# A change to a kernel

A Trainium2 kernel in raw Bass. Each change is traced through the code before it is run; then its result is given, and at the end why.

## The inputs

From the reference program:

~~~python
kernel_name = 'mk_conv_preact_d2_conv_nchw32_r2_99e93e'
_drawn_inputs = setup_inputs
def setup_inputs(seed: int=0):
    np.random.seed(seed)
    _w = jnp.asarray
    def _rec_inputs():
        import jax
        import jax.numpy as jnp
        _gk = jax.random.key(seed)
        x = -0.000125 + 0.9999 * jax.random.normal(jax.random.fold_in(_gk, 1), (16, 32, 128, 128), jnp.float32)
        return x
    x = _rec_inputs()
    def _L0_conv_setup():
        import jax, jax.numpy as jnp
        import numpy as np
        STRIDE = 1
        PADDING = 1
        key = jax.random.key(seed)
        k1, k2 = jax.random.split(key)
        x = jax.random.normal(k1, (16, 32, 128, 128), dtype=jnp.float32)
        weight = jax.random.normal(k2, (32, 32, 3, 3), dtype=jnp.float32) * 0.05
        threshold = jnp.array([0.04], dtype=jnp.float32)
        return {'x': x, 'weight': weight, 'threshold': threshold}
    _L0_conv_all = _L0_conv_setup()
    _L0_conv_in = {k: v for k, v in _L0_conv_all.items() if k in ('weight', 'threshold')}
    del _L0_conv_all
    def _L1_conv_setup():
        import jax, jax.numpy as jnp
        import numpy as np
        BS, CIN, COUT, H, W, K = (16, 32, 32, 112, 112, 5)
        key = jax.random.key(seed)
        k1, k2 = jax.random.split(key)
        img = jax.random.normal(k1, (BS, CIN, H, W), dtype=jnp.float32)
        kernel = jax.random.uniform(k2, (COUT, CIN, K, K), dtype=jnp.float32, minval=-0.1, maxval=0.1)
        bias = jnp.zeros((COUT,), dtype=jnp.float32)
        return {'img': img, 'kernel': kernel, 'bias': bias}
    _L1_conv_all = _L1_conv_setup()
    _L1_conv_in = {k: v for k, v in _L1_conv_all.items() if k in ('kernel', 'bias')}
    del _L1_conv_all
    return {'x': x, 'L0_conv_weight': _L0_conv_in['weight'], 'L0_conv_threshold': _L0_conv_in['threshold'], 'L1_conv_kernel': _L1_conv_in['kernel'], 'L1_conv_bias': _L1_conv_in['bias']}
def setup_inputs(seed=0):
    import zlib
    import numpy as np
    out = dict(_drawn_inputs(seed))
    spreads = {'L1_conv_bias': (0.0, 0.1)}
    factors = {}
    for name, (base, spread) in spreads.items():
        noise = np.random.default_rng([zlib.crc32(name.encode()), seed]).standard_normal(out[name].shape)
        drawn = base * np.exp(spread * noise) if base else spread * noise
        out[name] = jnp.asarray(drawn.astype(out[name].dtype))
    for name, factor in factors.items():
        out[name] = (out[name] * factor).astype(out[name].dtype)
    return out
~~~

## The kernel

This version passes the check below. Parts that the changes do not touch are left out, as marked.

~~~python
from contextlib import ExitStack
import concourse.bass as bass
import concourse.mybir as mybir
F32 = mybir.dt.float32
F16 = mybir.dt.float16
U32 = mybir.dt.uint32
ALU = mybir.AluOpType
ACT = mybir.ActivationFunctionType
AX = mybir.AxisListType
C = 32
Q = 4
P = Q * C
K3, K5 = 3, 5
GROUP = 2
EPS = 1e-5
BANKS = 4
LAG = 3
ALONE = 8
MEMBERS = Q * GROUP
T3, T5 = K3 * K3, K5 * K5
X3_BANK, X5_BANK = 0, 4
X_SLOTS, MID_SLOTS = 2, 5
XB_SLOTS, MB_SLOTS = 6, 3
PIECES = 2
PIX = 2.0 ** 7
WTOP = 2.0 ** 14
def two_blocks(nc, x, w3_dram, thr_dram, w5_dram, bias_dram, mix_dram, out):
    N, _, H, W = x.shape
    HALVES = 2 * N
    STEPS = HALVES + LAG
    PITCH = W + 4
    A = H // (2 * Q * Q)
    R3, R5 = A * Q + K3 - 1, A * Q + K5 - 1
    with ExitStack() as ctx:
        def sbuf(name, shape, dt=F32):
            return ctx.enter_context(nc.sbuf_tensor(name, shape, dt))
        def sem(name):
            return ctx.enter_context(nc.semaphore(name))
        mv_dram = nc.dram_tensor("mv_scratch", (N, P, 2, 2), F32, kind="Internal").ap()
        x_bands = sbuf("x_bands", [P, XB_SLOTS, R3, W])
        mid_bands = sbuf("mid_bands", [P, MB_SLOTS, R5, W])
        x_own = sbuf("x_own", [P, X_SLOTS, BANKS, A * W])
        mid = sbuf("mid", [P, MID_SLOTS, BANKS, A * W])
        conv_out = sbuf("conv_out", [P, BANKS, A * W])
        x3_hi = sbuf("x3_hi", [P, R3, PITCH], F16)
        x3_lo = sbuf("x3_lo", [P, R3, PITCH], F16)
        x5_hi = sbuf("x5_hi", [P, R5, PITCH], F16)
        x5_lo = sbuf("x5_lo", [P, R5, PITCH], F16)
        mix_in = sbuf("mix_in", [P, P + MEMBERS])
        mix, which = mix_in[:, 0:P], mix_in[:, P:P + MEMBERS]
# ... lines 51 to 58 left out
        sums = sbuf("sums", [P, 2, 2])
        gmean = sbuf("gmean", [P, 2])
        gvar = sbuf("gvar", [P, 2])
        root = sbuf("root", [P, 2])
        rinv = sbuf("rinv", [P, 2])
        newton = sbuf("newton", [P, 2])
        gscale = sbuf("gscale", [P, 2])
        nbias = sbuf("nbias", [P, 2])
        zeros = sbuf("zeros", [P, 2 * W])
        w3 = sbuf("w3", [P, T3, C])
        w5 = sbuf("w5", [P, T5, C])
        w3n = sbuf("w3n", [P, T3, C])
        s3_hi = sbuf("s3_hi", [P, T3, C], F16)
        s3_lo = sbuf("s3_lo", [P, T3, C], F16)
        s5_hi = sbuf("s5_hi", [P, T5, C], F16)
        s5_lo = sbuf("s5_lo", [P, T5, C], F16)
# ... lines 75 to 79 left out
        total = sbuf("total", [P, 2])
# ... lines 81 to 85 left out
        bound = sbuf("bound", [P, 2])
        power = sbuf("power", [P, 2])
        wfac = sbuf("wfac", [P, 2])
        unscale = sbuf("unscale", [P, 2])
        psum = ctx.enter_context(nc.psum_tensor("psum", [P, 8, A * W], F32))
        w3_loaded = sem("w3_loaded")
        thr_loaded = sem("thr_loaded")
        w_loaded = sem("w_loaded")
        w5_bounded = sem("w5_bounded")
        bias_loaded = sem("bias_loaded")
        w5_scaled = sem("w5_scaled")
        w5_hi_made = sem("w5_hi_made")
# ... lines 98 to 101 left out
        w5_split = sem("w5_split")
        x_bands_in = [sem(f"x_bands_in{n}") for n in range(XB_SLOTS)]
        mid_bands_in = [sem(f"mid_bands_in{n}") for n in range(MB_SLOTS)]
        x_own_in = [sem(f"x_own_in{n}") for n in range(X_SLOTS)]
# ... lines 106 to 124 left out
        hi3_done = sem("hi3_done")
# ... lines 126 to 133 left out
        scaled = sem("scaled")
# ... lines 135 to 146 left out
        def has3(s):
            return 0 <= s < HALVES
        def has5(s):
            return LAG <= s < HALVES + LAG
        def exchanged(s):
            if s == 2:
                return [("x", 2)]
            if not (LAG <= s < HALVES and s % 2):
                return []
            return [("mid", s // 2)] + ([("x", (s + 3) // 2)] if (s + 3) // 2 < N else [])
        EXCHANGES = [s for s in range(HALVES) if exchanged(s)]
        def exchange_number(s):
            return EXCHANGES.index(s) + 1
        LATE = HALVES - LAG - 1
        HALF_BANKS = BANKS // 2
        LAST = HALVES - 1
        LAST_GROUPS = (slice(HALF_BANKS, BANKS), slice(0, HALF_BANKS))
        def added_before(k, b):
            return BANKS * min(k, LATE) + HALF_BANKS * max(k - LATE, 0) + b
        def column(kind):
            return slice(0, 1) if kind == "x" else slice(1, 2)
        ROOTS = [("x", 0), ("x", 1), ("mid", 0)] + [stat for t in range(HALVES) for stat in exchanged(t)]
        MOVES = Q * Q + 2
        ON_SCALAR = range(1, LAG + 1)
        CLEARED = 4 + XB_SLOTS + 2 * MB_SLOTS
        def quad(q):
            return slice(q * C, (q + 1) * C)
        def own_rows(image, r, j):
            return image.rearrange("c (r i m j) w -> r j c (i m) w", r=2, i=BANKS, j=Q)[r, j]
        def as_rows(t, j, slot, banks=slice(0, BANKS)):
            return t[quad(j), slot, banks, :].rearrange("p i (m w) -> p (i m) w", w=W)
        def band(r, i, halo):
            first = A * Q * (BANKS * r + i) - halo
            return max(first, 0), min(first + A * Q + 2 * halo, H), max(-first, 0)
        def pad_rows(r, halo):
            return (0, slice(0, halo)) if r == 0 else (Q - 1, slice(A * Q + halo, A * Q + 2 * halo))
        def piece(h, i, j):
            first = A * i - (1 if j >= 2 and i else 0)
            last = A * (i + 1) + (1 if j < 2 and i + 1 < BANKS else 0)
            top = 2 + j + A * (first - A * i)
            return (mid_bands[quad(i), h % MB_SLOTS, top:top + A * (last - first - 1) + 1:A, :],
                    as_rows(mid, j, h % MID_SLOTS)[:, first:last, :])
        block = ctx.enter_context(nc.Block())
        @block.sync
        def _(sp):
            def load_own(h):
                for j in range(Q):
                    sp.dma_start(as_rows(x_own, j, h % X_SLOTS), own_rows(x[h // 2], h % 2, j),
                                 ).then_inc(x_own_in[h % X_SLOTS], 16)
            def store_out(k, banks, quads=range(Q)):
                for j in quads:
                    sp.dma_start(own_rows(out[k // 2], k % 2, j)[:, A * banks.start:A * banks.stop, :],
                                 as_rows(mid, j, k % MID_SLOTS, banks)).then_inc(out_stored[k % MID_SLOTS], 16)
            def load_bands(h):
                for i in range(Q):
                    y0, y1, at = band(h % 2, i, 1)
                    sp.dma_start(x_bands[quad(i), h % XB_SLOTS, at:at + y1 - y0, :], x[h // 2][:, y0:y1, :],
                                 ).then_inc(x_bands_in[h % XB_SLOTS], 16)
            def move_mid(h):
                sp.wait_ge(mid_made, PIECES * (h + 1))
                for i in range(Q):
                    for j in range(Q):
                        to, rows = piece(h, i, j)
                        sp.dma_start(to, rows).then_inc(mid_bands_in[h % MB_SLOTS], 16)
            def move_edges(n, source, to):
                sp.wait_ge(mid_made, PIECES * (2 * n + source + 1))
                for e in range(2):
                    if source < to:
                        sp.dma_start(mid_bands[quad(0), (2 * n + 1) % MB_SLOTS, e, :],
                                     mid[quad(2 + e), 2 * n % MID_SLOTS, BANKS - 1, (A - 1) * W:A * W],
                                     ).then_inc(mid_bands_in[(2 * n + 1) % MB_SLOTS], 16)
                    else:
                        sp.dma_start(mid_bands[quad(Q - 1), 2 * n % MB_SLOTS, 2 + A * Q + e, :],
                                     mid[quad(e), (2 * n + 1) % MID_SLOTS, 0, 0:W],
                                     ).then_inc(mid_bands_in[2 * n % MB_SLOTS], 16)
            for q in range(Q // 2):
                sp.dma_start(w3[quad(q), :, :], w3_dram.rearrange("i a b o -> i (a b) o")).then_inc(w3_loaded, 16)
            load_bands(0)
            load_bands(1)
            load_bands(2)
            for q in range(Q):
                sp.dma_start(w5[quad(q), :, :], w5_dram.rearrange("i a b o -> i (a b) o")).then_inc(w_loaded, 16)
            load_bands(3)
            load_own(0)
            load_own(1)
            sp.wait_ge(mid_made, PIECES)
            load_own(2)
            move_mid(0)
            move_edges(0, 1, 0)
            load_bands(4)
            load_own(3)
            move_edges(0, 0, 1)
            load_bands(5)
            move_mid(2)
            load_bands(6)
            load_bands(7)
            sp.wait_ge(a5_whole, 1)
            load_own(LAG + 1)
            move_edges(1, 1, 0)
            move_edges(1, 0, 1)
            move_mid(LAG)
            load_own(LAG + 2)
            load_bands(8)
            for s in range(LAG + 1, STEPS + 1):
                if has5(s - 1):
                    k = s - 1 - LAG
                    if k < LATE:
                        sp.wait_ge(out_added, BANKS * (k + 1))
                        store_out(k, slice(0, BANKS))
                    elif k == LAST:
                        for g, banks in enumerate(LAST_GROUPS):
                            sp.wait_ge(last_out, g + 1)
                            store_out(k, banks, range(Q // 2))
                    else:
                        sp.wait_ge(late_added, k - LATE + 1)
                        store_out(k, slice(HALF_BANKS, BANKS))
                        sp.wait_ge(out_added, added_before(k, HALF_BANKS))
                        store_out(k, slice(0, HALF_BANKS))
                if has3(s + XB_SLOTS - 1):
                    sp.wait_ge(norm1, s + 1)
                    load_bands(s + XB_SLOTS - 1)
                if has3(s):
                    if s % 2:
                        move_edges(s // 2, 1, 0)
                        move_edges(s // 2, 0, 1)
                    move_mid(s)
                    if has3(s + X_SLOTS):
                        load_own(s + X_SLOTS)
            for n in range(MID_SLOTS):
                sp.wait_ge(out_stored[n], 16 * Q * sum(1 if k < LATE else 2 for k in range(n, HALVES, MID_SLOTS)))
        @block.gpsimd
        def _(pool):
            for t in (x3_hi, x3_lo, x5_hi, x5_lo):
                nc.gpsimd.memset(t[:, :, 0:2], 0.0)
                nc.gpsimd.memset(t[:, :, PITCH - 2:PITCH], 0.0).then_inc(zeroed, 1)
            cleared = 4
            for n in range(XB_SLOTS):
                pool.wait_ge(zeroed, cleared)
                q, at = pad_rows(n % 2, 1)
                nc.gpsimd.memset(x_bands[quad(q), n, at, :], 0.0).then_inc(zeroed, 1)
                cleared += 1
            for n in range(MB_SLOTS):
                for r in range(2):
                    pool.wait_ge(zeroed, cleared)
                    q, at = pad_rows(r, 2)
                    nc.gpsimd.memset(mid_bands[quad(q), n, at, :], 0.0).then_inc(zeroed, 1)
                    cleared += 1
            pool.wait_ge(zeroed, CLEARED)
            pool.wait_ge(mid_made, PIECES * 2)
            for i in range(Q):
                for j in range(Q):
                    to, rows = piece(1, i, j)
                    pool.dma_start(to, rows).then_inc(mid1_moved, 16)
                if i == 1:
                    pool.wait_ge(w5_bounded, 1)
                    nc.gpsimd.tensor_scalar(w5[:, :, :], w5[:, :, :], wfac[:, 1:2], None, ALU.mult).then_inc(w5_scaled, 1)
                elif i == 2:
                    pool.wait_ge(w5_hi_made, 1)
                    nc.gpsimd.tensor_tensor(s5_lo[:, :, :], w5[:, :, :], s5_hi[:, :, :], ALU.subtract).then_inc(w5_split, 1)
            def add_out(k, b):
                pool.wait_ge(conv5_out, added_before(k, b + 1))
                m = mid[:, k % MID_SLOTS, b, :]
                nc.gpsimd.tensor_tensor(m, m, conv_out[:, b, :], ALU.add).then_inc(out_added, 1)
            for k in range(LAST):
                for b in range(BANKS if k < LATE else HALF_BANKS):
                    add_out(k, b)
                if k == LATE + 1:
                    pool.wait_ge(bias_loaded, 16 * Q)
                    pool.wait_ge(norm2, HALVES)
                    m = mid[:, LAST % MID_SLOTS, :, :]
                    nc.gpsimd.tensor_scalar(m, m, bias[:, 0:1], None, ALU.add).then_inc(bias_added, 1)
        @block.scalar
        def _(act):
            def take_root(stat):
                act.wait_ge(var_ready, ROOTS.index(stat) + 1)
                at = column(stat[0])
                nc.scalar.activation(root[:, at], gvar[:, at], ACT.Sqrt).then_inc(root_ready, 1)
            def high3(h):
                act.wait_ge(norm1, h + 1)
                if h:
                    act.wait_ge(high3_whole, h)
                nc.scalar.activation(x3_hi[:, :, 2:2 + W], x_bands[:, h % XB_SLOTS, :, :], ACT.Copy).then_inc(hi3_done, 1)
                act.drain().then_inc(x3_hi_go, 1)
            def high3_first():
                act.wait_ge(scale_known, 1)
                act.wait_ge(zeroed, CLEARED)
                nc.scalar.activation(x3_hi[:, :, 2:2 + W], x_bands[:, 0, :, :], ACT.Identity,
                                     bias=nbias[:, 0:1], scale=gscale[:, 0:1]).then_inc(act_scaled, 1)
                act.wait_ge(act_scaled, 1)
                q, at = pad_rows(0, 1)
                nc.scalar.activation(x3_hi[quad(q), at, 2:2 + W], zeros[quad(q), 0:W].rearrange("p (a w) -> p a w", w=W),
                                     ACT.Copy).then_inc(hi3_done, 1)
                act.drain().then_inc(x3_hi_go, 1)
            def high5_first():
                nonlocal by_scalar
                by_scalar += 1
                act.wait_ge(scale_known, 3)
                act.wait_ge(mid_bands_in[0], 16 * MOVES)
                nc.scalar.activation(x5_hi[:, :, 2:2 + W], mid_bands[:, 0, :, :], ACT.Identity,
                                     bias=nbias[:, 1:2], scale=gscale[:, 1:2]).then_inc(act_scaled, 1)
                act.wait_ge(act_scaled, by_scalar)
                q, at = pad_rows(0, 2)
                nc.scalar.activation(x5_hi[quad(q), at, 2:2 + W], zeros[quad(q), :].rearrange("p (a w) -> p a w", w=W),
                                     ACT.Copy).then_inc(hi5_done, 1)
            def high_w5():
                act.wait_ge(w5_scaled, 1)
                nc.scalar.activation(s5_hi[:, :, :], w5[:, :, :], ACT.Copy).then_inc(w5_hi_made, 1)
            def high5(k):
                act.wait_ge(norm2, k + 1)
                if k:
                    act.wait_ge(a5_whole, k)
                nc.scalar.activation(x5_hi[:, :, 2:2 + W], mid_bands[:, k % MB_SLOTS, :, :], ACT.Copy).then_inc(hi5_done, 1)
            def scale_by(which, v):
                nonlocal by_scalar
                by_scalar += 1
                at = slice(which, which + 1)
                nc.scalar.activation(v, v, ACT.Identity, bias=nbias[:, at], scale=gscale[:, at]).then_inc(act_scaled, 1)
                act.wait_ge(act_scaled, by_scalar)
            def normalize3(h):
                act.wait_ge(scale_known, 1 if h < 2 else 2)
                act.wait_ge(x_bands_in[h % XB_SLOTS], 16 * Q * (h // XB_SLOTS + 1))
                act.wait_ge(bn_x, BANKS * (h + 1))
                scale_by(0, x_bands[:, h % XB_SLOTS, :, :])
                q, at = pad_rows(h % 2, 1)
                nc.scalar.activation(x_bands[quad(q), h % XB_SLOTS, at, :],
                                     zeros[quad(q), 0:W].rearrange("p (a w) -> p a w", w=W), ACT.Copy).then_inc(norm1, 1)
            def normalize5(k):
                n = k % MB_SLOTS
                act.wait_ge(scale_known, 3 + k // 2)
                act.wait_ge(mid_bands_in[n], 16 * (MOVES * (k // MB_SLOTS + 1) - (Q * Q if n == 1 else 0)))
                if k == 1:
                    act.wait_ge(mid1_moved, 16 * Q * Q)
                scale_by(1, mid_bands[:, n, :, :])
                q, at = pad_rows(k % 2, 2)
                nc.scalar.activation(mid_bands[quad(q), n, at, :],
                                     zeros[quad(q), :].rearrange("p (a w) -> p a w", w=W), ACT.Copy).then_inc(norm2, 1)
            def take_conv5(k, b):
                if k == 0 and b == 0:
                    act.wait_ge(bias_loaded, 16 * Q)
                act.wait_ge(b5_whole, k + 1)
                if k:
                    act.wait_ge(out_added, added_before(k - 1, b + 1))
                nc.scalar.activation(conv_out[:, b, :], psum[:, X5_BANK + b, :], ACT.Identity,
                                     bias=bias[:, 0:1], scale=unscale[:, 1:2]).then_inc(conv5_out, 1)
            def spread_stats(s):
                e = exchange_number(s)
                act.wait_ge(mv_ready, e)
                act.dma_start(mv_dram[e - 1], mv[:, :, :]).then_inc(mv_out, 16)
            def gather_stats(s):
                e = exchange_number(s)
                act.wait_ge(mv_out, 16 * e)
                act.dma_start(every_mv[:, :, :, :].rearrange("p q k v -> p (q k v)"),
                              mv_dram[e - 1:e].rearrange("a q k v -> a (q k v)").to_broadcast([P, 4 * P]),
                              ).then_inc(mv_in, 16)
            act.dma_start(thr[:, :], thr_dram.rearrange("(a o) -> a o", a=1).to_broadcast([P, 1])).then_inc(thr_loaded, 16)
            for q in range(Q // 2, Q):
                act.dma_start(w3[quad(q), :, :], w3_dram.rearrange("i a b o -> i (a b) o")).then_inc(w3_loaded, 16)
            act.dma_start(mix_in[:, :], mix_dram).then_inc(mix_loaded, 16)
            for q in range(Q):
                act.dma_start(bias[quad(q), :], bias_dram.rearrange("(o a) -> o a", a=1)).then_inc(bias_loaded, 16)
            by_scalar = 1
            act.wait_ge(zeros_set, 1)
# ... lines 409 to 412 left out
            for s in range(STEPS + 1):
                gathered = exchanged(s - 1)
                if has5(s - 1) and s <= LAST + LAG:
                    k = s - 1 - LAG
                    for b in range(BANKS if k < LATE else HALF_BANKS):
                        take_conv5(k, b)
                if LATE + LAG < s <= LAST + LAG:
                    act.wait_ge(late_out, s - LATE - LAG)
                if s == LAG:
                    act.wait_ge(w5_split, 1)
                if has5(s):
                    act.drain().then_inc(x5_hi_go, 1)
                if s == LAG:
                    spread_stats(s - 1)
                if gathered:
                    gather_stats(s - 1)
                    for stat in gathered:
                        take_root(stat)
                if s == 0:
                    high3(1)
                    take_root(("x", 1))
                    normalize3(2)
                elif s == 1:
                    high3(2)
                    normalize3(3)
                elif s == 2:
                    high3(3)
                    high_w5()
                    take_root(("mid", 0))
                    high5_first()
                else:
                    if has5(s + 1):
                        normalize5(s + 1 - LAG)
                    if has3(s + 1):
                        high3(s + 1)
                    if has5(s + 1):
                        high5(s + 1 - LAG)
                if exchanged(s) and s >= LAG:
                    spread_stats(s)
            for g, banks in enumerate(LAST_GROUPS):
                act.wait_ge(last_out, g + 1)
                for j in range(Q // 2, Q):
                    act.dma_start(own_rows(out[LAST // 2], LAST % 2, j)[:, A * banks.start:A * banks.stop, :],
                                  as_rows(mid, j, LAST % MID_SLOTS, banks)).then_inc(out_stored[LAST % MID_SLOTS], 16)
        @block.vector
        def _(dve):
# ... lines 459 to 464 left out
            def own_step(ins):
                steps_w[0] += 1
                ins.then_inc(wchain, 1)
                dve.wait_ge(wchain, steps_w[0])
            def stat_step(ins):
                steps_g[0] += 1
                ins.then_inc(gstep, 1)
                dve.wait_ge(gstep, steps_g[0])
            def over_partitions(to, src):
                n = src.shape[1]
                own_step(nc.vector.tensor_copy(across[:, 0:n, :], src.unsqueeze(2).to_broadcast([P, n, C])))
                own_step(nc.vector.transpose(turned[:, 0:n, :].rearrange("p n c -> p (n c)"),
                                             across[:, 0:n, :].rearrange("p n c -> p (n c)")))
                own_step(nc.vector.tensor_reduce(to, turned[:, 0:n, :], AX.X, ALU.add))
            def largest(w, n):
                own_step(nc.vector.tensor_reduce(bound[:, n:n + 1], w[:, :, :].rearrange("p t o -> p (t o)"), AX.X,
                                                 ALU.max, apply_absolute_value=True))
            def power_of_two(n):
                at = slice(n, n + 1)
                own_step(nc.vector.tensor_scalar(power[:, at], total[:, at], 2.0 ** -100, None, ALU.max))
                own_step(nc.vector.tensor_scalar(power[:, at].bitcast(U32), power[:, at].bitcast(U32), 0x7F800000, None,
                                                 ALU.bitwise_and))
                own_step(nc.vector.reciprocal(wfac[:, at], power[:, at]))
                own_step(nc.vector.tensor_scalar(wfac[:, at], wfac[:, at], WTOP, None, ALU.mult))
            def undo_power(n):
                at = slice(n, n + 1)
                nc.vector.tensor_scalar(unscale[:, at], power[:, at], 1.0 / (WTOP * PIX), None, ALU.mult)
            def split_w3():
                own_step(nc.vector.tensor_scalar(w3n[:, :, :], w3n[:, :, :], wfac[:, 0:1], None, ALU.mult))
                own_step(nc.vector.tensor_copy(s3_hi[:, :, :], w3n[:, :, :]))
                nc.vector.tensor_tensor(s3_lo[:, :, :], w3n[:, :, :], s3_hi[:, :, :], ALU.subtract).then_inc(w3_go, 1)
            def setup3():
                dve.wait_ge(w3_loaded, 16 * Q)
# ... lines 498 to 513 left out
                undo_power(0)
            def stats_in(h, banks):
                dve.wait_ge(x_bands_in[h % XB_SLOTS], 16 * Q * (h // XB_SLOTS + 1))
                for b in banks:
                    rows = x_bands[:, h % XB_SLOTS, 1 + A * b:1 + A * (b + 1), :]
                    nc.vector.bn_stats(bn_in[:, h // 2 % 2, h % 2, b, :], rows.rearrange("p a w -> p (a w)")).then_inc(bn_x, 1)
            def aggregate(kind, n, told=None):
                if kind == "x":
                    dve.wait_ge(bn_x, BANKS * 2 * (n + 1))
                    src = bn_in[:, n % 2, :, :, :]
                else:
                    dve.wait_ge(bn_mid, BANKS * 2 * (n + 1))
                    src = bn_out[:, :, :, :]
                ins = nc.vector.bn_aggr(mv[:, 0 if kind == "x" else 1, :], src.rearrange("p r b k -> p (r b k)"))
                if told is not None:
                    ins.then_inc(told, 1)
            def set_apart(kind, n):
                at = 0 if kind == "x" else 1
                dve.wait_ge(bn_x if kind == "x" else bn_mid, BANKS * 2 * (n + 1))
                src = bn_in[:, n % 2, :, :, :] if kind == "x" else bn_out[:, :, :, :]
                stat_step(nc.vector.bn_aggr(mv[:, at, :], src.rearrange("p r b k -> p (r b k)")))
                dve.wait_ge(mix_loaded, 16)
                for v in range(2):
                    nc.vector.tensor_scalar(apart[:, v, :], which, mv[:, at, v:v + 1], None, ALU.mult).then_inc(apart_go, 1)
            def combine(stat):
                at = column(stat[0])
                dve.wait_ge(members_mixed, ROOTS.index(stat) + 1)
                stat_step(nc.vector.tensor_copy(members[:, :, :].rearrange("p v r -> p (v r)"), psum[:, X5_BANK, 0:2 * MEMBERS]))
                nc.vector.scalar_tensor_tensor(product[:, 0, 0:MEMBERS], members[:, 1, :], 1.0, ones[:, 0:MEMBERS],
                                               ALU.mult, ALU.mult, accum_out=sums[:, 0, at])
                stat_step(nc.vector.scalar_tensor_tensor(product[:, 1, 0:MEMBERS], members[:, 0, :], 1.0, ones[:, 0:MEMBERS],
                                                         ALU.mult, ALU.mult, accum_out=gmean[:, at]))
                stat_step(nc.vector.tensor_scalar(deviation[:, 0:MEMBERS], members[:, 0, :], float(MEMBERS), gmean[:, at],
                                                  ALU.mult, ALU.subtract))
                stat_step(nc.vector.scalar_tensor_tensor(product[:, 0, 0:MEMBERS], deviation[:, 0:MEMBERS], 1.0 / MEMBERS,
                                                         deviation[:, 0:MEMBERS], ALU.mult, ALU.mult,
                                                         accum_out=sums[:, 1, at]))
                nc.vector.scalar_tensor_tensor(gvar[:, at], sums[:, 0, at], EPS, sums[:, 1, at],
                                               ALU.add, ALU.add).then_inc(var_ready, 1)
            def group_stats(stat):
                at = column(stat[0])
                means, variances = every_mv[:, :, at.start, 0], every_mv[:, :, at.start, 1]
                nc.vector.scalar_tensor_tensor(product[:, 0, :], variances, 1.0, mix, ALU.mult, ALU.mult,
                                               accum_out=sums[:, 0, at])
                stat_step(nc.vector.scalar_tensor_tensor(product[:, 1, :], means, 1.0, mix, ALU.mult, ALU.mult,
                                                         accum_out=gmean[:, at]))
                stat_step(nc.vector.scalar_tensor_tensor(deviation[:, :], means, gmean[:, at], mix,
                                                         ALU.subtract, ALU.mult))
                stat_step(nc.vector.scalar_tensor_tensor(product[:, 0, :], deviation[:, :], float(Q * GROUP), deviation[:, :],
                                                         ALU.mult, ALU.mult, accum_out=sums[:, 1, at]))
                nc.vector.scalar_tensor_tensor(gvar[:, at], sums[:, 0, at], EPS, sums[:, 1, at],
                                               ALU.add, ALU.add).then_inc(var_ready, 1)
            def scale_of(stat):
                at = column(stat[0])
                dve.wait_ge(root_ready, ROOTS.index(stat) + 1)
                stat_step(nc.vector.reciprocal(rinv[:, at], root[:, at]))
                stat_step(nc.vector.tensor_tensor(newton[:, at], gvar[:, at], rinv[:, at], ALU.mult))
                stat_step(nc.vector.tensor_tensor(newton[:, at], newton[:, at], rinv[:, at], ALU.mult))
                stat_step(nc.vector.tensor_scalar(newton[:, at], newton[:, at], -0.5, 1.5, ALU.mult, ALU.add))
                stat_step(nc.vector.scalar_tensor_tensor(gscale[:, at], rinv[:, at], PIX, newton[:, at],
                                                         ALU.mult, ALU.mult))
                if stat[0] == "mid" or stat[1] < 2:
                    nc.vector.scalar_tensor_tensor(nbias[:, at], gmean[:, at], -1.0, gscale[:, at],
                                                   ALU.mult, ALU.mult).then_inc(scale_known, 1)
            def normalize3(h):
                dve.wait_ge(x_bands_in[h % XB_SLOTS], 16 * Q * (h // XB_SLOTS + 1))
                if h == 0:
                    dve.wait_ge(hi3_done, 1)
                v = x_bands[:, h % XB_SLOTS, :, :]
                nc.vector.tensor_scalar(v, v, gmean[:, 0:1], gscale[:, 0:1], ALU.subtract, ALU.mult).then_inc(scaled, 1)
                dve.wait_ge(scaled, h + 1 - (len(ON_SCALAR) if h else 0))
                q, at = pad_rows(h % 2, 1)
                pad = x_bands[quad(q), h % XB_SLOTS, at, :]
                if h:
                    nc.vector.memset(pad, 0.0).then_inc(norm1, 1)
                else:
                    nc.vector.memset(pad, 0.0).then_inc(first_cleared, 1)
                    dve.wait_ge(first_cleared, 1)
                    nc.vector.drain().then_inc(norm1, 1)
            def normalize5_first():
                dve.wait_ge(mid_bands_in[0], 16 * MOVES)
                dve.wait_ge(hi5_done, 1)
                v = mid_bands[:, 0, :, :]
                nc.vector.tensor_scalar(v, v, gmean[:, 1:2], gscale[:, 1:2], ALU.subtract, ALU.mult).then_inc(mid_scaled, 1)
                dve.wait_ge(mid_scaled, 1)
                q, at = pad_rows(0, 2)
                nc.vector.memset(mid_bands[quad(q), 0, at, :], 0.0).then_inc(first_cleared, 1)
                dve.wait_ge(first_cleared, 2)
                nc.vector.drain().then_inc(norm2, 1)
            def low3(h):
                dve.wait_ge(hi3_done, h + 1)
                if h:
                    dve.wait_ge(c3_whole, h)
                nc.vector.tensor_tensor(x3_lo[:, :, 2:2 + W], x_bands[:, h % XB_SLOTS, :, :], x3_hi[:, :, 2:2 + W],
                                        ALU.subtract).then_inc(x3_lo_go, 1)
            def low5(k):
                dve.wait_ge(hi5_done, k + 1)
                if k:
                    dve.wait_ge(b5_whole, k)
                nc.vector.tensor_tensor(x5_lo[:, :, 2:2 + W], mid_bands[:, k % MB_SLOTS, :, :], x5_hi[:, :, 2:2 + W],
                                        ALU.subtract).then_inc(x5_lo_go, 1)
            def take_conv3(h):
                if h >= MID_SLOTS:
                    dve.wait_ge(out_stored[h % MID_SLOTS], 16 * Q * (h // MID_SLOTS))
                dve.wait_ge(x_own_in[h % X_SLOTS], 16 * Q * (h // X_SLOTS + 1))
                dve.wait_ge(c3_whole, h + 1)
                each = BANKS // PIECES
                for p in range(PIECES):
                    at = slice(each * p, each * (p + 1))
                    nc.vector.scalar_tensor_tensor(mid[:, h % MID_SLOTS, at, :],
                                                   psum[:, X3_BANK + at.start:X3_BANK + at.stop, :], unscale[:, 0:1],
                                                   x_own[:, h % X_SLOTS, at, :], ALU.mult, ALU.add).then_inc(mid_made, 1)
                dve.drain().then_inc(bank3_go, 1)
            def stats_out(h):
                for b in range(BANKS):
                    dve.wait_ge(mid_made, PIECES * h + b * PIECES // BANKS + 1)
                    nc.vector.bn_stats(bn_out[:, h % 2, b, :], mid[:, h % MID_SLOTS, b, :]).then_inc(bn_mid, 1)
            def take_late(k):
                dve.wait_ge(b5_whole, k + 1)
                if k == LATE:
                    dve.wait_ge(bias_loaded, 16 * Q)
                    dve.wait_ge(out_added, BANKS * LATE)
                else:
                    dve.wait_ge(late_added, k - LATE)
                at = slice(HALF_BANKS, BANKS)
                nc.vector.tensor_scalar(conv_out[:, at, :], psum[:, X5_BANK + at.start:X5_BANK + at.stop, :],
                                        unscale[:, 1:2], bias[:, 0:1], ALU.mult, ALU.add).then_inc(late_out, 1)
            def add_late(k):
                dve.wait_ge(late_out, k - LATE + 1)
                m = mid[:, k % MID_SLOTS, HALF_BANKS:BANKS, :]
                nc.vector.tensor_tensor(m, m, conv_out[:, HALF_BANKS:BANKS, :], ALU.add).then_inc(late_added, 1)
            setup3()
            stats_in(0, range(BANKS))
            stats_in(1, range(BANKS))
            set_apart("x", 0)
            dve.drain().then_inc(bank3_go, 1)
            combine(("x", 0))
            scale_of(("x", 0))
            stats_in(2, range(BANKS))
            dve.wait_ge(zeroed, CLEARED)
            normalize3(0)
            low3(0)
            stats_in(3, range(BANKS))
            set_apart("x", 1)
            dve.wait_ge(w_loaded, 16 * Q)
            largest(w5, 1)
            take_conv3(0)
            low3(1)
            combine(("x", 1))
            scale_of(("x", 1))
            stats_out(0)
            take_conv3(1)
            low3(2)
            over_partitions(total[:, 1:2], bound[:, 1:2])
            power_of_two(1)
            undo_power(1)
            nc.vector.drain().then_inc(w5_bounded, 1)
            stats_out(1)
            set_apart("mid", 0)
            take_conv3(2)
            combine(("mid", 0))
            scale_of(("mid", 0))
            low3(LAG)
            normalize5_first()
            low5(0)
            stats_in(4, range(BANKS))
            stats_in(5, range(BANKS))
            aggregate("x", 2, mv_ready)
            stats_out(2)
            stats_in(2 * LAG, range(BANKS))
            stats_in(2 * LAG + 1, range(BANKS))
            dve.wait_ge(mv_in, 16)
            group_stats(("x", 2))
            scale_of(("x", 2))
            normalize3(LAG + 1)
# ... lines 689 to 693 left out
            for s in range(LAG + 1, STEPS):
# ... lines 695 to 708 left out
                if s % 2:
                    for h in (s + 3, s + 4):
                        if has3(h):
                            stats_in(h, range(BANKS))
                if has3(s):
                    take_conv3(s)
# ... lines 715 to 723 left out
            for at in LAST_GROUPS:
                m = mid[:, LAST % MID_SLOTS, at, :]
                nc.vector.scalar_tensor_tensor(m, psum[:, X5_BANK + at.start:X5_BANK + at.stop, :], unscale[:, 1:2], m,
                                               ALU.mult, ALU.add).then_inc(last_out, 1)
        @block.tensor
        def _(pe):
            def columns(k, part=slice(None)):
                for dx in sorted(range(k), key=lambda d: abs(d - k // 2))[part]:
                    x0 = 2 - k // 2 + dx
                    yield dx, x0, max(0, 2 - x0), min(W, W + 2 - x0)
            def pairs(w, src, k, bank, start=False, every=None, part=slice(None)):
                for dx, x0, c0, c1 in columns(k, part):
                    for dy in range(1, k):
# ... lines 737 to 749 left out
            def singles(w, src, k, bank):
                for dx, x0, c0, c1 in columns(k):
                    for i in range(Q):
                        for j in range(Q):
                            dy = 0 if j % 2 == 0 else k - 1
                            at = dx * k + k - 1 - dy
                            ins = nc.tensor.matmul(
                                psum[quad(j), bank + i, :].rearrange("p (a w) -> p a w", a=A)[:, :, c0:c1], w[quad(i), at, :],
                                src[quad(i), j + dy:j + dy + A * (A - 1) + 1:A, x0 + c0:x0 + c1],
                                start=False, stop=True, skip_group_check=True, tile_position=(i * C, j * C))
                return ins
            def pairs3_high():
                pe.wait_ge(bank3_go, 1)
                pe.wait_ge(x3_hi_go, 1)
                pairs(s3_hi, x3_hi, K3, X3_BANK, start=True, every=x3_hi_go)
                pairs(s3_lo, x3_hi, K3, X3_BANK, every=bank3_go)
            def pairs3_low():
                pe.wait_ge(x3_lo_go, 1)
                pairs(s3_hi, x3_lo, K3, X3_BANK, every=x3_lo_go)
            def singles3():
                singles(s3_hi, x3_hi, K3, X3_BANK)
                singles(s3_lo, x3_hi, K3, X3_BANK).then_inc(high3_whole, 1)
                singles(s3_hi, x3_lo, K3, X3_BANK).then_inc(c3_whole, 1)
            def singles5():
                pe.wait_ge(x5_lo_go, 1)
                singles(s5_hi, x5_lo, K5, X5_BANK)
                singles(s5_hi, x5_hi, K5, X5_BANK)
                singles(s5_lo, x5_hi, K5, X5_BANK).then_inc(a5_whole, 1)
            def pairs5_low():
                pairs(s5_hi, x5_lo, K5, X5_BANK, every=x5_lo_go).then_inc(b5_whole, 1)
            def mix_members(stat):
                pe.wait_ge(apart_go, 2 * (ROOTS.index(stat) + 1))
                nc.tensor.matmul(psum[:, X5_BANK, 0:2 * MEMBERS], mix, apart[:, :, :].rearrange("p v r -> p (v r)"),
                                 start=True, stop=True).then_inc(members_mixed, 1)
            def keep_warm(n):
                for _ in range(n):
                    nc.tensor.matmul(psum[:, X5_BANK + 3, :], warm[:, 0:P], warm[:, :], start=True, stop=True)
# ... lines 787 to 853 left out
_INS = ["x", "L0_conv_weight", "L0_conv_threshold", "L1_conv_kernel", "L1_conv_bias"]
def kernel(**inputs):
# ... lines 856 to 860 left out
    for name in _INS:
# ... lines 862 to 865 left out
        args.append(nc.dram_tensor(name + "_dram", a.shape, mybir.dt.from_np(a.dtype), kind="ExternalInput").ap())
# ... lines 867 to 869 left out
    which = (member[:, None] == np.arange(MEMBERS)[None, :]).astype(np.float32)
    mix = np.ascontiguousarray(np.concatenate([mix, which], axis=1))
    arrays["mix_dram"] = mix
    args.append(nc.dram_tensor("mix_dram", mix.shape, F32, kind="ExternalInput").ap())
    shape = arrays["x_dram"].shape
    args.append(nc.dram_tensor("out_dram", shape, F32, kind="ExternalOutput").ap())
# ... lines 876 to 878 left out
~~~

## The check

Each version is built for the chip and then run in the instruction-level simulator with its race detector on. The run must end, and the outputs must be finite and agree with the reference within bounds. A version can fail by a data race, a semaphore race, a deadlock, NaN or inf, wrong values, a read of memory that it has not written, or a refusal by the build. The simulator fills memory that was never written with NaN and refuses most reads of bytes that still belong to an earlier tile.

## Change 1, to the kernel above

~~~diff
--- before.py
+++ after.py
@@ -21,6 +21,7 @@
 X3_BANK, X5_BANK = 0, 4
 X_SLOTS, MID_SLOTS = 2, 5
 XB_SLOTS, MB_SLOTS = 6, 3
+SPARE = 4
 PIECES = 2
 PIX = 2.0 ** 7
 WTOP = 2.0 ** 14
@@ -189,16 +190,20 @@
         block = ctx.enter_context(nc.Block())
         @block.sync
         def _(sp):
-            def load_own(h):
+            def load_own(h, behind=None, count=0):
                 for j in range(Q):
+                    if behind is not None and j == 1:
+                        sp.wait_ge(behind, 16 * count)
                     sp.dma_start(as_rows(x_own, j, h % X_SLOTS), own_rows(x[h // 2], h % 2, j),
                                  ).then_inc(x_own_in[h % X_SLOTS], 16)
             def store_out(k, banks, quads=range(Q)):
                 for j in quads:
                     sp.dma_start(own_rows(out[k // 2], k % 2, j)[:, A * banks.start:A * banks.stop, :],
                                  as_rows(mid, j, k % MID_SLOTS, banks)).then_inc(out_stored[k % MID_SLOTS], 16)
-            def load_bands(h):
+            def load_bands(h, behind=None, count=0):
                 for i in range(Q):
+                    if behind is not None and i == 1:
+                        sp.wait_ge(behind, 16 * count)
                     y0, y1, at = band(h % 2, i, 1)
                     sp.dma_start(x_bands[quad(i), h % XB_SLOTS, at:at + y1 - y0, :], x[h // 2][:, y0:y1, :],
                                  ).then_inc(x_bands_in[h % XB_SLOTS], 16)
@@ -222,24 +227,24 @@
             for q in range(Q // 2):
                 sp.dma_start(w3[quad(q), :, :], w3_dram.rearrange("i a b o -> i (a b) o")).then_inc(w3_loaded, 16)
             load_bands(0)
-            load_bands(1)
-            load_bands(2)
+            load_bands(1, x_bands_in[0], Q)
             for q in range(Q):
                 sp.dma_start(w5[quad(q), :, :], w5_dram.rearrange("i a b o -> i (a b) o")).then_inc(w_loaded, 16)
-            load_bands(3)
-            load_own(0)
-            load_own(1)
+            load_bands(2, x_bands_in[1], Q)
+            load_bands(3, x_bands_in[2], Q)
+            load_own(0, x_bands_in[3], Q)
+            load_own(1, x_own_in[0], Q)
             sp.wait_ge(mid_made, PIECES)
-            load_own(2)
+            load_own(2, x_own_in[1], Q)
             move_mid(0)
             move_edges(0, 1, 0)
-            load_bands(4)
-            load_own(3)
+            load_bands(4, mid_bands_in[0], MOVES)
+            load_own(3, x_bands_in[4], Q)
             move_edges(0, 0, 1)
-            load_bands(5)
+            load_bands(5, x_own_in[1], 2 * Q)
             move_mid(2)
-            load_bands(6)
-            load_bands(7)
+            load_bands(6, mid_bands_in[2], Q * Q)
+            load_bands(7, x_bands_in[0], 2 * Q)
             sp.wait_ge(a5_whole, 1)
             load_own(LAG + 1)
             move_edges(1, 1, 0)
@@ -292,17 +297,15 @@
                     nc.gpsimd.memset(mid_bands[quad(q), n, at, :], 0.0).then_inc(zeroed, 1)
                     cleared += 1
             pool.wait_ge(zeroed, CLEARED)
+            pool.wait_ge(w5_bounded, 1)
+            nc.gpsimd.tensor_scalar(w5[:, :, :], w5[:, :, :], wfac[:, 1:2], None, ALU.mult).then_inc(w5_scaled, 1)
+            pool.wait_ge(w5_hi_made, 1)
+            nc.gpsimd.tensor_tensor(s5_lo[:, :, :], w5[:, :, :], s5_hi[:, :, :], ALU.subtract).then_inc(w5_split, 1)
             pool.wait_ge(mid_made, PIECES * 2)
             for i in range(Q):
                 for j in range(Q):
                     to, rows = piece(1, i, j)
                     pool.dma_start(to, rows).then_inc(mid1_moved, 16)
-                if i == 1:
-                    pool.wait_ge(w5_bounded, 1)
-                    nc.gpsimd.tensor_scalar(w5[:, :, :], w5[:, :, :], wfac[:, 1:2], None, ALU.mult).then_inc(w5_scaled, 1)
-                elif i == 2:
-                    pool.wait_ge(w5_hi_made, 1)
-                    nc.gpsimd.tensor_tensor(s5_lo[:, :, :], w5[:, :, :], s5_hi[:, :, :], ALU.subtract).then_inc(w5_split, 1)
             def add_out(k, b):
                 pool.wait_ge(conv5_out, added_before(k, b + 1))
                 m = mid[:, k % MID_SLOTS, b, :]
@@ -430,6 +433,7 @@
                         take_root(stat)
                 if s == 0:
                     high3(1)
+                    high_w5()
                     take_root(("x", 1))
                     normalize3(2)
                 elif s == 1:
@@ -437,7 +441,6 @@
                     normalize3(3)
                 elif s == 2:
                     high3(3)
-                    high_w5()
                     take_root(("mid", 0))
                     high5_first()
                 else:
@@ -577,13 +580,11 @@
                                                    ALU.mult, ALU.mult).then_inc(scale_known, 1)
             def normalize3(h):
                 dve.wait_ge(x_bands_in[h % XB_SLOTS], 16 * Q * (h // XB_SLOTS + 1))
-                if h == 0:
-                    dve.wait_ge(hi3_done, 1)
-                v = x_bands[:, h % XB_SLOTS, :, :]
-                nc.vector.tensor_scalar(v, v, gmean[:, 0:1], gscale[:, 0:1], ALU.subtract, ALU.mult).then_inc(scaled, 1)
+                v = x_bands[:, h % XB_SLOTS if h else SPARE, :, :]
+                nc.vector.tensor_scalar(v, x_bands[:, h % XB_SLOTS, :, :], gmean[:, 0:1], gscale[:, 0:1], ALU.subtract, ALU.mult).then_inc(scaled, 1)
                 dve.wait_ge(scaled, h + 1 - (len(ON_SCALAR) if h else 0))
                 q, at = pad_rows(h % 2, 1)
-                pad = x_bands[quad(q), h % XB_SLOTS, at, :]
+                pad = x_bands[quad(q), h % XB_SLOTS if h else SPARE, at, :]
                 if h:
                     nc.vector.memset(pad, 0.0).then_inc(norm1, 1)
                 else:
@@ -604,7 +605,7 @@
                 dve.wait_ge(hi3_done, h + 1)
                 if h:
                     dve.wait_ge(c3_whole, h)
-                nc.vector.tensor_tensor(x3_lo[:, :, 2:2 + W], x_bands[:, h % XB_SLOTS, :, :], x3_hi[:, :, 2:2 + W],
+                nc.vector.tensor_tensor(x3_lo[:, :, 2:2 + W], x_bands[:, h % XB_SLOTS if h else SPARE, :, :], x3_hi[:, :, 2:2 + W],
                                         ALU.subtract).then_inc(x3_lo_go, 1)
             def low5(k):
                 dve.wait_ge(hi5_done, k + 1)
@@ -646,17 +647,21 @@
             stats_in(0, range(BANKS))
             stats_in(1, range(BANKS))
             set_apart("x", 0)
+            dve.wait_ge(w_loaded, 16 * Q)
+            largest(w5, 1)
             dve.drain().then_inc(bank3_go, 1)
             combine(("x", 0))
             scale_of(("x", 0))
-            stats_in(2, range(BANKS))
             dve.wait_ge(zeroed, CLEARED)
             normalize3(0)
+            over_partitions(total[:, 1:2], bound[:, 1:2])
+            power_of_two(1)
+            undo_power(1)
             low3(0)
+            nc.vector.drain().then_inc(w5_bounded, 1)
+            stats_in(2, range(BANKS))
             stats_in(3, range(BANKS))
             set_apart("x", 1)
-            dve.wait_ge(w_loaded, 16 * Q)
-            largest(w5, 1)
             take_conv3(0)
             low3(1)
             combine(("x", 1))
@@ -664,10 +669,6 @@
             stats_out(0)
             take_conv3(1)
             low3(2)
-            over_partitions(total[:, 1:2], bound[:, 1:2])
-            power_of_two(1)
-            undo_power(1)
-            nc.vector.drain().then_inc(w5_bounded, 1)
             stats_out(1)
             set_apart("mid", 0)
             take_conv3(2)
~~~

### Trace

1. Hunks in order.
 - `SPARE = 4` names a slot of `x_bands` (`XB_SLOTS` = 6).
 - `load_own` and `load_bands` get an optional wait on the sync queue after their first DMA.
 - The sync prologue passes such waits on `x_bands_in`, `x_own_in` and `mid_bands_in`, and issues the `w5` loads before bands 2.
 - The gpsimd `w5` scaling and the `s5_lo` subtraction move ahead of the `piece(1, i, j)` moves.
 - The scalar `high_w5()` moves from s = 2 to s = 0.
 - The vector `normalize3(0)` writes slot 4 instead of slot 0 and loses its `hi3_done` wait; `low3(0)` reads slot 4.
 - The vector prologue moves `largest(w5, 1)`, `over_partitions`, `power_of_two(1)`, `undo_power(1)`, the `w5_bounded` drain and `stats_in(2)`.

2. Sync waits, first part. With Q = 4, each full load adds 64. `load_bands(1, x_bands_in[0], Q)` waits for 64, which band 0 supplied. Bands 2 wait for `x_bands_in[1]` at 64, bands 3 for `x_bands_in[2]` at 64, own 0 for `x_bands_in[3]` at 64 and own 1 for `x_own_in[0]` at 64. Each count is the complete sum of DMAs already issued on that semaphore, so neither a partial completion nor another transfer can fill it. None depends on a compute engine.

3. Sync waits, second part.
 - After `mid_made` reaches 2, own 2 waits for `x_own_in[1]` at 64 (own 1).
 - `move_mid(0)` puts 16 DMAs on `mid_bands_in[0]` and `move_edges(0, 1, 0)` puts 2. `load_bands(4, ..., MOVES)` waits for 16*18 = 288, exactly their sum.
 - Own 3 waits for `x_bands_in[4]` at 64.
 - Band 5 waits for `x_own_in[1]` at 128: own 1 and own 3.
 - Band 6 waits for `mid_bands_in[2]` at 256: the 16 DMAs of `move_mid(2)`. The edges for half 2 come only with `move_edges(1, 1, 0)`, later on this queue.
 - Band 7 waits for `x_bands_in[0]` at 128: bands 0 and 6.

 Every total is already issued ahead of its wait, so no wait starves.

4. Could the sync queue now hold back something that its own wait needs? The compute-dependent waits there, up to `load_own(LAG + 1)`, are `mid_made` 2, 4 and 6, and `a5_whole`. `take_conv3(0)` needs own 0 and bands 0, and `take_conv3(1)` needs own 1 and bands 1. All are issued before the first `mid_made` wait. `take_conv3(2)` needs own 2 and bands 2, issued before `move_mid(2)`. No loop is closed.

5. Who owns slot 4 when `normalize3(0)` writes it? Gpsimd clears its pad row, `pad_rows(0, 1)`, and vector waits for `zeroed` at `CLEARED` just before `normalize3(0)`. The next writer is `load_bands(4)`, behind `sp.wait_ge(mid_made, PIECES)`. `mid_made` reaches 2 only in `take_conv3(0)`, which follows `low3(0)` and waits for `c3_whole`. `c3_whole` needs the PE products with `x3_lo`, for which PE waits on `x3_lo_go`, incremented by `low3(0)` itself. The last slot-4 reader is therefore complete before band 4 overwrites it.

6. Contents of slot 4. The scale reads all 18 rows of slot 0: loaded rows, plus quad 0's row 0, cleared by gpsimd. The result is waited through `scaled` at 1. The memset covers `pad_rows(0, 1)` in `SPARE`, waited through `first_cleared` at 1, before `low3(0)` reads. The vector page warns that its DRAIN gap does not protect a same-engine read; here these two semaphore waits protect it. When band 4 arrives (an even half, at = 1), quad 0's row 0 is left at zero, and `pad_rows(4 % 2, 1)` names that same row for its later clearing.

7. What did the deleted `hi3_done` wait protect? It stopped the in-place write of slot 0 while scalar read it in `high3_first`. Both engines now only read slot 0. `low3(0)` keeps `dve.wait_ge(hi3_done, h + 1)`, so `x3_hi` is complete for the subtraction. Slot 0 is next overwritten by band 6, after `mid_made` has shown conv 0 finished; that covers scalar's read through `x3_hi_go` and PE, and vector's read through its own waits. Quad 0's row 0 in slot 0 remains zero from gpsimd, as band 6 needs.

8. Does freeing vector make `norm1` ambiguous? The visible wait in `high3(1)` is for 2. It needs vector's increment for half 0 and scalar's for half 1; scalar's `normalize3(2)` stands after that wait in its program, so it cannot replace vector's. The wait for 3 follows scalar's half 2 increment. The initial scalar calls (lines 409 to 412) are left out. No printed line waits for `norm1` at 1, since `high3(0)` is not called in what is shown.

9. `w5` chain. `largest` waits for `w_loaded` at 64 and ends in `own_step`, so `bound[:, 1:2]` is complete before `over_partitions`. That helper and `power_of_two` wait after every step through `wchain`, whose counter follows issue order. The scratch `across` and `turned` was last used in setup by the same waiting helper, as far as the printed lines show. The `w5_bounded` drain comes after `undo_power(1)`, so both `wfac[:, 1:2]` and `unscale[:, 1:2]` are published before gpsimd writes `w5`. Scalar's later reading of `unscale` follows `w5_split`, which follows `w5_bounded`.

10. Is there a cycle through the earlier `high_w5`? Scalar at s = 0 finishes `high3(1)`, which needs `norm1` at 2 and `high3_whole` at 1, then waits for `w5_scaled`. Gpsimd needs `w5_bounded`, and vector gives it after `low3(0)`, which needs only `hi3_done` at 1. Gpsimd then needs `w5_hi_made`, given by this same call. Vector reaches `combine(("x", 1))` needing `hi3_done` at 2, already issued by scalar, plus PE work for half 0. `take_root(("x", 1))` then finds `var_ready` at 2. Gpsimd next waits for `mid_made` at 4, from `take_conv3(1)`, which needs nothing from the `piece(1)` moves. Scalar needs `mid1_moved` only in `normalize5(1)`, at s = 3. The chain runs forward. The PE main sequence is left out.

11. `bank3_go` now comes after `w_loaded`. The `w5` loads wait on sync only for band 0's completion, so PE is delayed but not stuck. `s5_hi` and `s5_lo` are written earlier than before; PE's use comes behind `x5_hi_go`, and scalar waits for `w5_split` at s = LAG before that drain.

12. Statistics. `stats_in(2)` moves after `low3(0)` and still precedes `stats_in(3)`, so `bn_x` counts 12 and 16 keep their meaning. Scalar's `normalize3(2)` waits for `bn_x` at 12 before changing slot 2. `gmean` and `gscale` column 0 are rewritten by `combine(("x", 1))` and `scale_of(("x", 1))` only after `low3(1)`, whose `hi3_done` wait covers scalar's use for half 1. The second statistic waits on `members_mixed` as before.

13. Weighing. The riskiest new access is the borrowed slot 4. It is closed before by `dve.wait_ge(zeroed, CLEARED)` and after by `sp.wait_ge(mid_made, PIECES)`. All added sync waits equal sums already issued, and no wait cycle appears. What remains is the left-out scalar and PE lines and the aliases in the unseen allocations. The forecast is that the version passes.

Verdict before the run: it passes the check (chance of passing: 91 in 100).

### Result

The version passed the check. It also gave the right result on a Trainium2 chip.

## Why change 1 passed

A near version failed with a semaphore race:

~~~text
SemaphoreRace: SP (I-59) waits for semaphore $112 x_bands_in0 >= 32, which can be met by SP (I-54) (incremented it to 16), SP (I-55) (incremented it to 32) and also by SP (I-56) (incremented it to 48), SP (I-57) (incremented it to 64): on hardware the wait may pass after either.
~~~

From that version to this one:

~~~diff
--- before.py
+++ after.py
@@ -24,5 +24,4 @@
 SPARE = 4
 PIECES = 2
-IN_FLIGHT = 3
 PIX = 2.0 ** 7
 WTOP = 2.0 ** 14
@@ -192,13 +191,8 @@
         @block.sync
         def _(sp):
-            def landed(i, before, before_base, own, own_base):
-                if i < IN_FLIGHT:
-                    sp.wait_ge(before, 16 * (before_base + Q - IN_FLIGHT + i + 1))
-                else:
-                    sp.wait_ge(own, 16 * (own_base + i + 1 - IN_FLIGHT))
-            def load_own(h, behind=None):
+            def load_own(h, behind=None, count=0):
                 for j in range(Q):
-                    if behind is not None:
-                        landed(j, *behind, x_own_in[h % X_SLOTS], Q * (h // X_SLOTS))
+                    if behind is not None and j == 1:
+                        sp.wait_ge(behind, 16 * count)
                     sp.dma_start(as_rows(x_own, j, h % X_SLOTS), own_rows(x[h // 2], h % 2, j),
                                  ).then_inc(x_own_in[h % X_SLOTS], 16)
@@ -207,16 +201,14 @@
                     sp.dma_start(own_rows(out[k // 2], k % 2, j)[:, A * banks.start:A * banks.stop, :],
                                  as_rows(mid, j, k % MID_SLOTS, banks)).then_inc(out_stored[k % MID_SLOTS], 16)
-            def load_bands(h, behind=None):
+            def load_bands(h, behind=None, count=0):
                 for i in range(Q):
-                    if behind is not None:
-                        landed(i, *behind, x_bands_in[h % XB_SLOTS], Q * (h // XB_SLOTS))
+                    if behind is not None and i == 1:
+                        sp.wait_ge(behind, 16 * count)
                     y0, y1, at = band(h % 2, i, 1)
                     sp.dma_start(x_bands[quad(i), h % XB_SLOTS, at:at + y1 - y0, :], x[h // 2][:, y0:y1, :],
                                  ).then_inc(x_bands_in[h % XB_SLOTS], 16)
-            def move_mid(h, paced=False):
+            def move_mid(h):
                 sp.wait_ge(mid_made, PIECES * (h + 1))
                 for i in range(Q):
-                    if paced and i > 1:
-                        sp.wait_ge(mid_bands_in[h % MB_SLOTS], 16 * Q * (i - 1))
                     for j in range(Q):
                         to, rows = piece(h, i, j)
@@ -236,23 +228,22 @@
                 sp.dma_start(w3[quad(q), :, :], w3_dram.rearrange("i a b o -> i (a b) o")).then_inc(w3_loaded, 16)
             load_bands(0)
-            load_bands(1, (x_bands_in[0], 0))
+            load_bands(1, x_bands_in[0], Q)
             for q in range(Q):
-                landed(q, x_bands_in[1], 0, w_loaded, 0)
                 sp.dma_start(w5[quad(q), :, :], w5_dram.rearrange("i a b o -> i (a b) o")).then_inc(w_loaded, 16)
-            load_bands(2, (w_loaded, 0))
-            load_bands(3, (x_bands_in[2], 0))
-            load_own(0, (x_bands_in[3], 0))
-            load_own(1, (x_own_in[0], 0))
+            load_bands(2, x_bands_in[1], Q)
+            load_bands(3, x_bands_in[2], Q)
+            load_own(0, x_bands_in[3], Q)
+            load_own(1, x_own_in[0], Q)
             sp.wait_ge(mid_made, PIECES)
-            load_own(2, (x_own_in[1], 0))
-            move_mid(0, paced=True)
+            load_own(2, x_own_in[1], Q)
+            move_mid(0)
             move_edges(0, 1, 0)
-            load_bands(4, (mid_bands_in[0], MOVES - Q))
-            load_own(3, (x_bands_in[4], 0))
+            load_bands(4, mid_bands_in[0], MOVES)
+            load_own(3, x_bands_in[4], Q)
             move_edges(0, 0, 1)
-            load_bands(5, (x_own_in[1], Q))
-            move_mid(2, paced=True)
-            load_bands(6, (mid_bands_in[2], Q * Q - Q))
-            load_bands(7, (x_bands_in[0], Q))
+            load_bands(5, x_own_in[1], 2 * Q)
+            move_mid(2)
+            load_bands(6, mid_bands_in[2], Q * Q)
+            load_bands(7, x_bands_in[0], 2 * Q)
             sp.wait_ge(a5_whole, 1)
             load_own(LAG + 1)
~~~

The easiest place to break was the pacing of sync loads by counts on semaphores shared by several DMAs. `load_bands(0)` puts four DMAs on `x_bands_in[0]`, total 64. `load_bands(1, x_bands_in[0], Q)` waits for `16 * count` = 64, which only all four completions can supply.

The near version's `landed` asked for `16 * (before_base + Q - IN_FLIGHT + i + 1)`, which is 32 at i = 0. The message lists I-54 to I-57 reaching 16, 32, 48 and 64. They are likely the four band 0 DMAs, and I-59 likely that first paced wait. The checker's rule comes from the message: different increments can meet 32. The Trainium skill's DMA page gives the chip's reason: each DMA's engines finish independently, so a later DMA's early increments can fill an earlier one's count.

The later waits keep full totals: 288 on `mid_bands_in[0]`, 128 on `x_own_in[1]`, 256 on `mid_bands_in[2]`, 128 on `x_bands_in[0]`. The waits stand at index 1, behind a DMA that increments another semaphore.

The borrowed slot 4 holds too. `dve.wait_ge(zeroed, CLEARED)` orders the clearing before it, and `sp.wait_ge(mid_made, PIECES)` keeps band 4 behind `take_conv3(0)`, hence behind `low3(0)`.

The trace in hindsight. The forecast was right. Steps 2 and 3 decided it: every added sync wait equals the sum already issued on its semaphore. Steps 5 to 7 closed the slot 4 risk.

Step 8 rested partly on the left-out initial scalar calls. Steps 10 and 11 rested partly on the left-out PE main sequence, and step 9 on unseen setup lines. The pass settles these doubts for the simulator, and the separate chip run gave the right result.

To carry over. When waits are added to pace DMAs that share a semaphore, check that each threshold equals the full sum issued on it so far, or that each increment it does not count is ordered after the wait or after the increments it counts, since otherwise a partial sum does not say which DMA landed. When a buffer slot is borrowed, trace its earlier writer and its next writer to a wait.
